# A change to a kernel

A Trainium2 kernel in Tile for eight cores. Each change is traced through the code before it is run; then its result is given, and at the end why.

## The reference

~~~python
import numpy as np
import jax
import jax.numpy as jnp
def _softmax(x, axis=-1):
    return jax.nn.softmax(x, axis=axis)
def _gelu(x):
    return jax.nn.gelu(x, approximate=True)
def _silu(x):
    return jax.nn.silu(x)
def _sigmoid(x):
    return jax.nn.sigmoid(x)
def _layernorm(x, axis=-1, eps=1e-05):
    m = jnp.mean(x, axis=axis, keepdims=True)
    v = jnp.var(x, axis=axis, keepdims=True)
    return (x - m) / jnp.sqrt(v + eps)
def _scatter_add(tgt, idx, src, axis=0):
    return tgt.at[idx].add(src)
def _segment_sum(src, seg, n):
    return jax.ops.segment_sum(src, seg, n)
kernel_name = 'mk_seq_preln_d1_jaxref_r8_2a67a3'
def setup_float32(seed: int=0):
    np.random.seed(seed)
    _w = jnp.asarray
    def _L0_attn_setup():
        import jax, jax.numpy as jnp
        import numpy as np
        EMBED_DIM = 128
        NUM_HEADS = 16
        HEAD_DIM = EMBED_DIM // NUM_HEADS
        NUM_DECAYS = 2
        BATCH = 2
        SEQ = 256
        W_SCALE = 0.02
        key = jax.random.key(0)
        ks = jax.random.split(key, 12)
        d = EMBED_DIM
        inp = {'x': jax.random.normal(ks[0], (BATCH, SEQ, d), dtype=jnp.float32), 'Wq': jax.random.normal(ks[1], (d, d), dtype=jnp.float32) * W_SCALE, 'bq': jnp.zeros((d,), dtype=jnp.float32), 'Wk': jax.random.normal(ks[2], (d, d), dtype=jnp.float32) * W_SCALE, 'bk': jnp.zeros((d,), dtype=jnp.float32), 'Wv': jax.random.normal(ks[3], (d, d), dtype=jnp.float32) * W_SCALE, 'bv': jnp.zeros((d,), dtype=jnp.float32), 'Wo': jax.random.normal(ks[4], (d, d), dtype=jnp.float32) * W_SCALE, 'bo': jnp.zeros((d,), dtype=jnp.float32), 'decay_params': jax.random.uniform(ks[5], (NUM_HEADS, NUM_DECAYS), dtype=jnp.float32), 'mix_weights': jax.random.normal(ks[6], (NUM_HEADS, NUM_DECAYS), dtype=jnp.float32)}
        return inp
    _L0_attn_in = _L0_attn_setup()
    def _L0_ffn_setup():
        import jax, jax.numpy as jnp
        import numpy as np
        TOP_P = 0.8
        B, T, H, F, E = (2, 256, 128, 512, 8)
        key = jax.random.key(0)
        k0, k1, k2, k3 = jax.random.split(key, 4)
        x = jax.random.normal(k0, (B, T, H), jnp.float32)
        Wr = jax.random.normal(k1, (H, E), jnp.float32) * 0.02
        br = jnp.zeros((E,), jnp.float32)
        W1 = jax.random.normal(k2, (E, H, F), jnp.float32) * 0.02
        b1 = jnp.zeros((E, F), jnp.float32)
        W2 = jax.random.normal(k3, (E, F, H), jnp.float32) * 0.02
        b2 = jnp.zeros((E, H), jnp.float32)
        return {'x': x, 'Wr': Wr, 'br': br, 'W1': W1, 'b1': b1, 'W2': W2, 'b2': b2}
    _L0_ffn_in = _L0_ffn_setup()
    _d = {'L0_attn_x': _L0_attn_in['x'], 'L0_attn_Wq': _L0_attn_in['Wq'], 'L0_attn_bq': _L0_attn_in['bq'], 'L0_attn_Wk': _L0_attn_in['Wk'], 'L0_attn_bk': _L0_attn_in['bk'], 'L0_attn_Wv': _L0_attn_in['Wv'], 'L0_attn_bv': _L0_attn_in['bv'], 'L0_attn_Wo': _L0_attn_in['Wo'], 'L0_attn_bo': _L0_attn_in['bo'], 'L0_attn_decay_params': _L0_attn_in['decay_params'], 'L0_attn_mix_weights': _L0_attn_in['mix_weights'], 'L0_ffn_Wr': _L0_ffn_in['Wr'], 'L0_ffn_br': _L0_ffn_in['br'], 'L0_ffn_W1': _L0_ffn_in['W1'], 'L0_ffn_b1': _L0_ffn_in['b1'], 'L0_ffn_W2': _L0_ffn_in['W2'], 'L0_ffn_b2': _L0_ffn_in['b2']}
    _x0 = _d['L0_attn_x']
    _d['L0_attn_x'] = jax.random.normal(jax.random.fold_in(jax.random.key(0), 1), (1, 2048, 128), dtype=_x0.dtype)
    del _x0
    return _d
def reference_float32(L0_attn_x, L0_attn_Wq, L0_attn_bq, L0_attn_Wk, L0_attn_bk, L0_attn_Wv, L0_attn_bv, L0_attn_Wo, L0_attn_bo, L0_attn_decay_params, L0_attn_mix_weights, L0_ffn_Wr, L0_ffn_br, L0_ffn_W1, L0_ffn_b1, L0_ffn_W2, L0_ffn_b2):
    def _L0_attn_ref(x, Wq, bq, Wk, bk, Wv, bv, Wo, bo, decay_params, mix_weights):
        import jax, jax.numpy as jnp
        import numpy as np
        EMBED_DIM = 128
        NUM_HEADS = 16
        HEAD_DIM = EMBED_DIM // NUM_HEADS
        NUM_DECAYS = 2
        BATCH = 2
        SEQ = 256
        W_SCALE = 0.02
        B, S, _ = x.shape
        H, D = (NUM_HEADS, HEAD_DIM)
        def proj(W, b):
            return (jnp.einsum('bse,fe->bsf', x, W) + b).reshape(B, S, H, D).transpose(0, 2, 1, 3)
        q = proj(Wq, bq)
        k = proj(Wk, bk)
        v = proj(Wv, bv)
        attn_scores = jnp.einsum('bhqd,bhkd->bhqk', q, k) / jnp.sqrt(jnp.float32(D))
        t = jnp.arange(S, dtype=jnp.float32)
        time_diffs = jnp.abs(t[:, None] - t[None, :])
        dp = jnp.clip(decay_params, 0.01, 0.9999)
        decay_masks = dp[:, :, None, None] ** time_diffs[None, None, :, :]
        mix = jax.nn.softmax(mix_weights, axis=-1)
        decay_mask = jnp.einsum('hnqk,hn->hqk', decay_masks, mix)
        attn_scores = attn_scores * decay_mask[None]
        attn_probs = jax.nn.softmax(attn_scores, axis=-1)
        out = jnp.einsum('bhqk,bhkd->bhqd', attn_probs, v)
        out = out.transpose(0, 2, 1, 3).reshape(B, S, H * D)
        return jnp.einsum('bse,fe->bsf', out, Wo) + bo
    def _L0_ffn_ref(x, Wr, br, W1, b1, W2, b2):
        import jax, jax.numpy as jnp
        import numpy as np
        TOP_P = 0.8
        B, T, H, F, E = (2, 256, 128, 512, 8)
        probs = jax.nn.softmax(x @ Wr + br, axis=-1)
        sorted_idx = jnp.argsort(-probs, axis=-1)
        sorted_probs = jnp.take_along_axis(probs, sorted_idx, axis=-1)
        cum = jnp.cumsum(sorted_probs, axis=-1)
        mask = cum < TOP_P
        mask = mask.at[..., 0].set(True)
        inv = jnp.argsort(sorted_idx, axis=-1)
        keep = jnp.take_along_axis(mask, inv, axis=-1)
        gate = probs * keep
        h = jax.nn.relu(jnp.einsum('bth,ehf->betf', x, W1) + b1[None, :, None, :])
        y = jnp.einsum('betf,efh->beth', h, W2) + b2[None, :, None, :]
        return jnp.einsum('bte,beth->bth', gate, y)
    x = L0_attn_x
    x = x + _L0_attn_ref(_layernorm(x, axis=-1), L0_attn_Wq, L0_attn_bq, L0_attn_Wk, L0_attn_bk, L0_attn_Wv, L0_attn_bv, L0_attn_Wo, L0_attn_bo, L0_attn_decay_params, L0_attn_mix_weights)
    x = x + _L0_ffn_ref(_layernorm(x, axis=-1), L0_ffn_Wr, L0_ffn_br, L0_ffn_W1, L0_ffn_b1, L0_ffn_W2, L0_ffn_b2)
    return x
_drawn_inputs = setup_float32
def setup_float32(seed=0):
    import zlib
    import numpy as np
    out = dict(_drawn_inputs(seed))
    spreads = {'L0_attn_bq': (0.0, 0.8),
     'L0_attn_bk': (0.0, 0.8),
     'L0_attn_bv': (0.0, 0.378),
     'L0_attn_bo': (0.0, 0.1),
     'L0_ffn_br': (0.0, 0.389),
     'L0_ffn_b1': (0.0, 0.8),
     'L0_ffn_b2': (0.0, 0.268)}
    factors = {'L0_attn_Wq': 8.0,
     'L0_attn_Wk': 8.0,
     'L0_attn_Wv': 8.0,
     'L0_attn_decay_params': 8.0,
     'L0_attn_mix_weights': 8.0,
     'L0_ffn_W1': 2.807}
    for name, (base, spread) in spreads.items():
        noise = np.random.default_rng([zlib.crc32(name.encode()), seed]).standard_normal(out[name].shape)
        drawn = base * np.exp(spread * noise) if base else spread * noise
        out[name] = jnp.asarray(drawn.astype(out[name].dtype))
    for name, factor in factors.items():
        out[name] = (out[name] * factor).astype(out[name].dtype)
    return out
def setup_inputs():
    return {k: jnp.asarray(v).astype(jnp.bfloat16) for k, v in setup_float32(0).items()}
def reference(**inputs):
    out = reference_float32(**{k: v.astype(jnp.float32) for k, v in inputs.items()})
    return jax.tree.map(lambda v: v.astype(jnp.bfloat16), out)
~~~

## The kernel

This version passes the check below. Parts that the changes do not touch are left out, as marked.

~~~python
import numpy as np
import ml_dtypes
import concourse.bass as bass
from concourse import mybir
from concourse.bass_isa import ReduceOp
DT = mybir.dt
BF = DT.bfloat16
F32 = DT.float32
ALU = mybir.AluOpType
AF = mybir.ActivationFunctionType
AX = mybir.AxisListType
ET = mybir.EngineType
PSUM = bass.MemoryType.PSUM
S, E, H, D, NX, FF = 2048, 128, 16, 8, 8, 512
P = 128
RS8 = float(1.0 / np.sqrt(8.0))
JUNK = 0
LO, HI = 1e-27, 1e36
SHIFT = -40.0
def input_shard_spec():
    return {}
def _head(T, g, hh):
    return 2 * (4 * T + g) + hh
def _constants():
    perm = np.zeros((P, 2, P), np.float32)
    hs = np.zeros((32, 2, 2, P), np.float32)
    hmask = np.zeros((P, 2), np.float32)
    hd0 = np.zeros((P, 2, H), np.float32)
    for row in range(P):
        g, hh, n, d = row // 32, (row // 16) % 2, (row // 8) % 2, row % 8
        hmask[row, hh] = 1
        for T in range(2):
            h = _head(T, g, hh)
            perm[h * D + d, T, row] = 1
            hs[h * 2 + n, T, 0, row] = 1
            hs[h * 2 + 1 - n, T, 1, row] = 1
            if d == 0:
                hd0[row, T, h] = 1
    ident = np.eye(P, dtype=np.float32)
    le = np.zeros((P, NX, NX), np.float32)
    for e in range(NX):
        le[:, e, e + 1 :] = 1e-37
    odd = (np.arange(P) % 2).astype(np.float32)[:, None]
    id8 = np.broadcast_to(np.eye(NX, dtype=np.float32), (P, NX, NX))
    c1 = np.concatenate(
        [ident, perm.reshape(P, -1), hmask, hd0.reshape(P, -1), le.reshape(P, -1), id8.reshape(P, -1), odd], axis=1
    )
    sel = np.zeros((P, 2, 2, P), np.float32)
    for T in range(2):
        for hh in range(2):
            for g in range(4):
                for d in range(D):
                    sel[_head(T, g, hh) * D + d, T, hh, 32 * g + 8 * hh + d] = 1
    sel = np.concatenate([sel.reshape(P, -1), ident - 1.0 / P], axis=1)
    et = np.zeros((8, 8), np.float32)
    for pid in range(8):
        for r in range(1, 8):
            et[pid, r] = 256 * (7 - r) if pid + r >= 8 else 256 * (r - 1)
    return hs.reshape(32, -1).astype(ml_dtypes.bfloat16), c1.astype(ml_dtypes.bfloat16), sel.astype(ml_dtypes.bfloat16), et
def kernel(tc, ins, outs):
    nc = tc.nc
    x = ins["L0_attn_x"][0]
    out = outs[0][0]
    hsnp, c1np, selnp, etnp = _constants()
    hsd = nc.inline_tensor(hsnp, name="hsd")
    c1d = nc.inline_tensor(c1np, name="c1d")
    seld = nc.inline_tensor(selnp, name="seld")
    etd = nc.inline_tensor(etnp, name="etd")
    mscr = nc.dram_tensor("mscr", [H, 256], BF, kind="Internal")
    with (
        tc.sbuf_pool(name="c", bufs=1) as cp,
        tc.sbuf_pool(name="w", bufs=2) as wp,
        tc.sbuf_pool(name="pp", bufs=10) as pp,
        tc.tile_pool(name="ps_s", bufs=3, space=PSUM) as pss,
        tc.tile_pool(name="ps_a", bufs=1, space=PSUM) as psa,
        tc.tile_pool(name="ps_m", bufs=1, space=PSUM) as psm,
    ):
        _body(tc, nc, ins, x, out, hsd, c1d, seld, etd, mscr, cp, wp, pp, pss, psa, psm)
def _body(tc, nc, ins, x, out, hsd, c1d, seld, etd, mscr, cp, wp, pp, pss, psa, psm):
    nvec, nact, npe, npool, nsp = nc.vector, nc.scalar, nc.tensor, nc.gpsimd, nc.sync
    WARM = 0
    def ps_tile(shape, dt=F32, name="pm", warm=0):
        warm = warm and WARM
        if not warm:
            return psm.tile(shape, dt, name=name, tag="pm")
        t = psm.tile([P, 512], F32, name=name, tag="pm")
        keep_warm(t, warm)
        n = int(np.prod(shape[1:]))
        v = t[: shape[0], 0:n]
        if len(shape) == 3:
            v = v.rearrange("p (a b) -> p a b", a=shape[1])
        return v
    def keep_warm(t, k, n=512):
        for _ in range(k):
            npe.matmul(t[:, 0:n], junk[:, 0:P], junk[:, 0:n], start=True, stop=True)
    def add_zeros(t, k):
        for _ in range(k):
            npe.matmul(t, junk[:, 0:P], junk[:], start=False, stop=False, skip_group_check=True)
    def sp_tile(name="sp"):
        return pss.tile([P, 2, 512], F32, name=name, tag="sp")
    pro = tc.manual_schedule(engines={ET.PE, ET.Activation, ET.DVE})
    pro.__enter__()
    junk = cp.tile([P, 512], BF, name="junk")
    nvec.memset(junk[:], 0.0)
    spid = nsp.partition_id()
    vpid = nvec.partition_id()
    side = [nvec.snap(((vpid + r) & 8) >> 3) for r in range(8)]
    xr = [cp.tile([P, 2, E], BF, name=f"x{r}") for r in range(8)]
    def load_x(r):
        b = nsp.snap(((spid + r) & 7) * 256) if r else nsp.snap(spid * 256)
        nsp.dma_start(out=xr[r][:], in_=x[bass.ds(b, 256), :].rearrange("(t p) e -> p t e", p=P))
    NC1 = c1d.shape[1]
    c1 = cp.tile([P, NC1], BF, name="c1")
    dpm = cp.tile([32, 2], BF, name="dpm")
    hs = cp.tile([32, 4, P], BF, name="hs_sel")
    brb = cp.tile([P, 2], BF, name="brb")
    et = cp.tile([P, 8], F32, name="et")
    wnat = cp.tile([P, 4, E], BF, name="wnat")
    bcol = cp.tile([P, 1], BF, name="bcol")
    nact.dma_start(out=c1[:], in_=c1d[:, :])
    nact.dma_start(out=hs[:], in_=hsd[:, :].rearrange("p (a b) -> p a b", a=4))
    nact.dma_start(out=dpm[:, 0:1], in_=ins["L0_attn_decay_params"].rearrange("h n -> (h n)").unsqueeze(1))
    nact.dma_start(out=dpm[:, 1:2], in_=ins["L0_attn_mix_weights"].rearrange("h n -> (h n)").unsqueeze(1))
    nact.preload_act_table_set("natural_log_exp_and_others")
    load_x(0)
    npool.dma_start(out=wnat[:, 1, :], in_=ins["L0_attn_Wq"][:, :])
    npool.dma_start(out=wnat[:, 0, :], in_=ins["L0_attn_Wk"][:, :])
    load_x(1)
    npool.dma_start(out=brb[:, 1:2], in_=ins["L0_attn_bk"][:].unsqueeze(1))
    npool.dma_start(out=brb[:, 0:1], in_=ins["L0_attn_bq"][:].unsqueeze(1))
    load_x(2)
    nsp.dma_start(out=wnat[:, 2, :], in_=ins["L0_attn_Wv"][:, :])
    nsp.dma_start(out=et[:], in_=etd[bass.ds(spid, 1), :].to_broadcast([P, 8]))
    for r in range(3, 8):
        load_x(r)
    nsp.dma_start(out=wnat[:, 3, :], in_=ins["L0_attn_Wo"][:, :])
    nsp.dma_start(out=bcol[:, 0:1], in_=ins["L0_attn_bv"][:].unsqueeze(1))
    selc = cp.tile([P, 5 * P], BF, name="sel")
    sel = selc[:, 0 : 4 * P].rearrange("p (a b c) -> p a b c", a=2, b=2)
    center = selc[:, 4 * P : 5 * P]
    w1 = cp.tile([P, NX, FF], BF, name="w1")
    w2 = cp.tile([P, NX, 4, E], BF, name="w2")
    wr = cp.tile([P, NX], BF, name="wr")
    brow = cp.tile([1, E + NX], BF, name="brow")
    b1n = cp.tile([32, P], BF, name="b1n")
    b2n = cp.tile([NX, E], BF, name="b2n")
    b1bc = cp.tile([P, NX * FF], BF, name="b1bc")
    nsp.dma_start(out=selc[:], in_=seld[:, :])
    nsp.dma_start(out=brow[:, 0:E], in_=ins["L0_attn_bo"][:].unsqueeze(0))
    nsp.dma_start(out=brow[:, E : E + NX], in_=ins["L0_ffn_br"][:].unsqueeze(0))
    nsp.dma_start(out=b1n[:], in_=ins["L0_ffn_b1"].rearrange("e (c p) -> (e c) p", p=P))
    nsp.dma_start(out=b2n[:], in_=ins["L0_ffn_b2"][:, :])
    nsp.dma_start(out=wr[:], in_=ins["L0_ffn_Wr"][:, :])
    nsp.dma_start(out=w1[:], in_=ins["L0_ffn_W1"].rearrange("e h f -> h e f"))
    nsp.dma_start(out=b1bc[:], in_=ins["L0_ffn_b1"].rearrange("e f -> (e f)").unsqueeze(0).to_broadcast([P, NX * FF]))
    nsp.dma_start(out=w2[:], in_=ins["L0_ffn_W2"].rearrange("e (c p) h -> p e c h", p=P))
    o = 0
    def cslice(n):
        nonlocal o
        r = c1[:, o : o + n]
        o += n
        return r
    ident = cslice(P)
    c_perm = cslice(2 * P)
    c_hmask = cslice(2)
    c_hd0, c_le, c_id8 = cslice(2 * H), cslice(64), cslice(64)
    c_oddb = cslice(1)
    eps = cp.tile([P, 1], F32, name="eps")
    nvec.memset(eps[:], 1e-5)
    mhalf = cp.tile([P, 2], F32, name="mhalf")
    nvec.memset(mhalf[:], -0.5)
    onesc = cp.tile([P, 1], BF, name="onesc")
    nvec.memset(onesc[:], 1.0)
    mean = cp.tile([P, P], BF, name="mean")
    npool.memset(mean[:], 1.0 / P)
    ones1 = cp.tile([1, P], BF, name="ones1")
    nvec.memset(ones1[:], 1.0)
    it = cp.tile([P, 2, 258], F32, name="it")
    npool.iota(it[:, 0, :], pattern=[[1, 258]], base=0, channel_multiplier=0, allow_small_or_imprecise_dtypes=True)
    npool.iota(it[:, 1, :], pattern=[[-1, 258]], base=257, channel_multiplier=0, allow_small_or_imprecise_dtypes=True)
    def ln_stats(nt, tiles, tag, act=False):
        st = wp.tile([P, nt, 6], F32, name="bst", tag="bst" + tag, bufs=4)
        mv = wp.tile([P, nt, 2], F32, name="bmv", tag="bmv" + tag, bufs=4)
        rs = wp.tile([P, nt], F32, name="rs", tag="rs" + tag, bufs=4)
        for i, t in enumerate(tiles):
            nvec.bn_stats(out=st[:, i, :], in_=t)
        for i in range(nt):
            nvec.bn_aggr(out=mv[:, i, :], in_=st[:, i, :])
        if act:
            nact.activation(rs[:], mv[:, :, 1], AF.Ln, bias=eps[:])
            nact.activation(rs[:], rs[:], AF.Exp, scale=-0.5)
        else:
            npool.tensor_scalar(out=rs[:], in0=mv[:, :, 1], scalar1=1e-5, scalar2=None, op0=ALU.add)
            npool.tensor_tensor(out=rs[:], in0=rs[:], in1=mhalf[:, 0:nt], op=ALU.pow)
        return mv, rs
    XN, XT, KT, VT = {}, {}, {}, {}
    pos1, pos2 = {}, {}
    def at(d, n, f):
        d.setdefault(n, []).append(f)
    HALF = {3: 1, 4: 3, 5: 4}
    def prep_ln(r, fast):
        MV[r] = ln_stats(2, [xr[r][:, i, :] for i in range(2)], "1", act=fast)
        prep_norm(r, npool, (0,) if r in HALF else (0, 1))
        if r in HALF:
            at(pos2, HALF[r], lambda: prep_norm(r, nvec, (1,)))
    MV = {}
    def prep_norm(r, eng, part=(0, 1)):
        mv, rs = MV[r]
        xn = XN[r] if r in XN else wp.tile([P, 2, E], BF, name="xn", bufs=4)
        for i in part:
            eng.tensor_scalar(
                out=xn[:, i, :], in0=xr[r][:, i, :], scalar1=mv[:, i, 0:1], scalar2=rs[:, i : i + 1],
                op0=ALU.subtract, op1=ALU.mult,
            )
        XN[r] = xn
    def prep_xt(*rs, act=False):
        xT = cp.tile([P, 256 * len(rs)], BF, name=f"xT{rs[0]}")
        pt = ps_tile([P, 2 * len(rs), P], BF)
        for j, r in enumerate(rs):
            for i in range(2):
                npe.transpose(pt[:, 2 * j + i, :], XN[r][:, i, :], ident)
            XT[r] = xT[:, 256 * j : 256 * j + 256]
        if act:
            nact.activation(xT[:], pt[:], AF.Copy)
        else:
            nvec.tensor_copy(xT[:], pt[:])
    def prep_k(r, between=None):
        kt = cp.tile([P, 2, 256], BF, name=f"kt{r}")
        ps = ps_tile([P, 2, 256], warm=1)
        for T in range(2):
            npe.matmul(ps[:, T, :], wkT[:, T, :], XT[r], start=True, stop=True)
        if between:
            between()
        for T in range(2):
            nvec.scalar_tensor_tensor(
                out=kt[:, T, :], in0=ps[:, T, :], scalar=brw[:, 1, T : T + 1],
                in1=tab[:, T, bass.ds(side[r], 1), 1:257].rearrange("p o f -> p (o f)"), op0=ALU.add, op1=ALU.mult,
            )
        KT[r] = kt
    def prep_v(r, pool=None):
        vt = cp.tile([P, 4, NX, 32], BF, name=f"vt{r}")
        npool.memset(vt[:, :, :, 16:32], 1.0)
        ps = psa.tile([P, 4, P], F32, name="v0", tag="acc") if pool else ps_tile([P, 4, P])
        for i in range(4):
            npe.matmul(ps[:, i, :], XT[r + i // 2][:, i % 2 * P : i % 2 * P + P], wvT[:], start=True, stop=True)
        nvec.tensor_copy(vt[:, :, :, 0:16], ps[:, :, :].rearrange("p t (a b) -> p t a b", a=8))
        VT[r], VT[r + 1] = vt[:, 0:2], vt[:, 2:4]
    wkT = cp.tile([P, 2, P], BF, name="wkT")
    wqT = cp.tile([P, 2, P], BF, name="wqT")
    wvT = cp.tile([P, P], BF, name="wvT")
    dpc = cp.tile([P, 2], F32, name="dpc")
    lnp = cp.tile([P, 2], F32, name="lnp")
    tab = cp.tile([P, 2, 2, 258], BF, name="tab")
    mx = cp.tile([P, 2], F32, name="mx")
    md = cp.tile([P, 2, 2], F32, name="md")
    me = cp.tile([P, 2, 2], F32, name="me")
    msum = cp.tile([P, 2], F32, name="msum")
    mix = cp.tile([P, 2], F32, name="mix")
    mixs = cp.tile([P, 2], F32, name="mixs")
    brw = cp.tile([P, 2, 2], F32, name="brw")
    hm = cp.tile([P, 2], F32, name="hm")
    sc = cp.tile([P, 2, 8], F32, name="sc")
    ksp = cp.tile([P, 2, 2, P], BF, name="ksp")
    q0m = cp.tile([P, 2, 256], BF, name="q0m")
    qsp = cp.tile([P, 2, 2, 2, P], BF, name="qsp")
    def special_k(ch):
        ko = P if ch == 0 else 0
        tb = tab[:, :, 0, 1:129] if ch == 0 else tab[:, :, 1, 129:257]
        nvec.tensor_tensor(out=ksp[:, ch, :, :], in0=kown[:, :, ko : ko + P], in1=tb, op=ALU.mult)
    def special_q(ch):
        t = wp.tile([P, 2, P], BF, name="qst")
        tb = tab[:, :, 1, 130:258] if ch == 0 else tab[:, :, 0, 0:128]
        nvec.tensor_tensor(out=t[:], in0=q0m[:, :, ch * P : ch * P + P], in1=tb, op=ALU.mult)
        for hh in range(2):
            nvec.tensor_scalar(
                out=qsp[:, ch, :, hh, :], in0=t[:], scalar1=hm[:, hh : hh + 1], scalar2=None, op0=ALU.mult
            )
    wt = psa.tile([P, 512], F32, name="wt", tag="acc")
    keep_warm(wt, 7)
    MV[0] = ln_stats(2, [xr[0][:, i, :] for i in range(2)], "0", act=True)
    dvp = ps_tile([P, 2, 2, 2])
    for T in range(2):
        for w in range(2):
            npe.matmul(dvp[:, T, w, :], hs[:, 2 * T + w, :], dpm[:], start=True, stop=True)
    keep_warm(wt, 1)
    wqp, wkp = sp_tile("wqp"), sp_tile("wkp")
    npe.matmul(wqp[:, 0, 0:256], wnat[:, 1, :], c_perm[:], start=True, stop=True)
    npe.matmul(wkp[:, 0, 0:256], wnat[:, 0, :], c_perm[:], start=True, stop=True)
    dv = cp.tile([P, 2, 2, 2], F32, name="dv")
    nvec.tensor_copy(dv[:], dvp[:])
    nvec.tensor_scalar(out=dpc[:], in0=dv[:, :, 0, 0], scalar1=0.01, scalar2=0.9999, op0=ALU.max, op1=ALU.min)
    nvec.tensor_tensor(out=mx[:], in0=dv[:, :, 0, 1], in1=dv[:, :, 1, 1], op=ALU.max)
    nvec.tensor_tensor(out=md[:], in0=dv[:, :, :, 1], in1=mx[:].unsqueeze(2).to_broadcast([P, 2, 2]), op=ALU.subtract)
    prep_norm(0, nvec)
    nact.activation(lnp[:], dpc[:], AF.Ln)
    nact.activation(me[:], md[:], AF.Exp)
    nact.activation(wqT[:], wqp[:, 0, 0:256].rearrange("p (a b) -> p a b", a=2), AF.Copy)
    nact.activation(wkT[:], wkp[:, 0, 0:256].rearrange("p (a b) -> p a b", a=2), AF.Copy)
    prep_xt(0, act=True)
    nact.activation(tab[:, 0, :, :], it[:], AF.Exp, scale=lnp[:, 0:1])
    MV[1] = ln_stats(2, [xr[1][:, i, :] for i in range(2)], "1")
    nvec.tensor_tensor(out=msum[:], in0=me[:, :, 0], in1=me[:, :, 1], op=ALU.add)
    nvec.reciprocal(msum[:], msum[:])
    keep_warm(wt, 2)
    bps = ps_tile([P, 2, 2])
    for T in range(2):
        npe.matmul(bps[:, T, :], c_perm[:, T * P : T * P + P], brb[:], start=True, stop=True)
    nvec.tensor_tensor(out=mix[:], in0=me[:, :, 0], in1=msum[:], op=ALU.mult)
    nvec.tensor_scalar(out=mixs[:], in0=mix[:], scalar1=RS8, scalar2=None, op0=ALU.mult)
    nvec.tensor_copy(brw[:].rearrange("p a t -> p t a"), bps[:])
    npool.tensor_copy(hm[:], c_hmask)
    nact.activation(tab[:, 1, :, :], it[:], AF.Exp, scale=lnp[:, 1:2])
    prep_norm(1, npool)
    qk, k0p, q1p = sp_tile("qk"), sp_tile("k0p"), psa.tile([P, 512], F32, name="q1p", tag="acc")
    kown = cp.tile([P, 2, 256], BF, name="kown")
    npe.matmul(qk[:, 0, 0:256], wqT[:, 0, :], XT[0], start=True, stop=True)
    npe.matmul(q1p[:, 0:256], wqT[:, 1, :], XT[0], start=True, stop=True)
    npe.matmul(k0p[:, 0, 0:256], wkT[:, 0, :], XT[0], start=True, stop=True)
    npe.matmul(qk[:, 1, 0:256], wkT[:, 1, :], XT[0], start=True, stop=True)
    jw = ps_tile([P, 512])
    npe.matmul(jw[:, 0:P], wnat[:, 2, :], ident[:], start=True, stop=True)
    nact.activation(wvT[:], jw[:, 0:P], AF.Copy)
    nvec.tensor_scalar(
        out=q0m[:, 0, :], in0=qk[:, 0, 0:256], scalar1=brw[:, 0, 0:1], scalar2=mixs[:, 0:1], op0=ALU.add, op1=ALU.mult
    )
    nvec.tensor_scalar(
        out=q0m[:, 1, :], in0=q1p[:, 0:256], scalar1=brw[:, 0, 1:2], scalar2=mixs[:, 1:2], op0=ALU.add, op1=ALU.mult
    )
    nvec.tensor_scalar(out=kown[:, 0, :], in0=k0p[:, 0, 0:256], scalar1=brw[:, 1, 0:1], scalar2=None, op0=ALU.add)
    nact.activation(kown[:, 1, :], qk[:, 1, 0:256], AF.Identity, bias=brw[:, 1, 1:2])
    for T in range(2):
        nact.activation(sc[:, T, :], et[:], AF.Exp, scale=lnp[:, T : T + 1])
    keep_warm(jw, 8)
    special_q(0)
    special_k(0)
    qT = cp.tile([P, 2, 2, 2, 2, P], BF, name="qT")
    qd = cp.tile([P, 2, 2, 2, P], BF, name="qd")
    def q_sides(ch, bb=None):
        qs = wp.tile([P, 2, 2, P], BF, name="qs")
        for sd in range(2):
            o2 = ch * P + (2 if sd == 0 else 0)
            nvec.tensor_tensor(
                out=qs[:, sd, :, :], in0=q0m[:, :, ch * P : ch * P + P], in1=tab[:, :, 1 - sd, o2 : o2 + P], op=ALU.mult
            )
        for hh in range(2):
            nvec.tensor_scalar(
                out=qT[:, ch, :, :, hh, :], in0=qs[:], scalar1=hm[:, hh : hh + 1], scalar2=None, op0=ALU.mult
            )
    def q_diag(ch):
        for hh in range(2):
            nvec.tensor_scalar(
                out=qd[:, ch, :, hh, :], in0=q0m[:, :, ch * P : ch * P + P], scalar1=hm[:, hh : hh + 1],
                scalar2=None, op0=ALU.mult,
            )
    QS = {}
    def make_q(ch, r):
        t = wp.tile([P, 2, 2, P], BF, name="qsel", tag="qsel", bufs=5)
        for T in range(2):
            nvec.tensor_scalar(
                out=t[:, T, :, :], in0=qT[:, ch, bass.ds(side[r], 1), T, :, :].rearrange("p o b c -> p (o b) c"),
                scalar1=sc[:, T, r : r + 1], scalar2=None, op0=ALU.mult,
            )
        QS[ch, r] = t
    dmsk = cp.tile([P, H, P], BF, name="dmsk")
    hd = cp.tile([P, 2, H], BF, name="hd")
    def diag_mask0():
        for T in range(2):
            nvec.tensor_scalar(
                out=hd[:, T, :], in0=c_hd0[:, T * H : T * H + H], scalar1=mix[:, T : T + 1], scalar2=None, op0=ALU.mult
            )
    def diag_mask1():
        ps = ps_tile([H, P])
        for T in range(2):
            npe.matmul(ps[:], hd[:, T, :], tab[:, T, 0, 0:P], start=(T == 0), stop=(T == 1))
        mext = cp.tile([H, 256], BF, name="mext")
        nvec.tensor_copy(mext[:, 127:255], ps[:])
        nvec.tensor_copy(mext[:, 0:127], ps[:, 127:0:-1])
        nvec.memset(mext[:, 255:256], 0.0)
        nsp.dma_start(out=mscr[:, :], in_=mext[:])
        nsp.dma_start(out=dmsk[:], in_=bass.AP(mscr, 0, [[1, P], [256, H], [1, P]]))
    woT = cp.tile([P, 2, P], BF, name="woT")
    woP = cp.tile([P, 2, 2, 2, E], BF, name="woP")
    bvb = cp.tile([P, P], BF, name="bvb")
    b1T = cp.tile([P, 32], F32, name="b1T")
    boc = cp.tile([1, 2, E], BF, name="boc")
    xcen = cp.tile([P, E], F32, name="xcen")
    def x_cen():
        npool.tensor_scalar(
            out=xcen[:], in0=xr[0][:, 1, :], scalar1=MV[0][0][:, 1, 0:1], scalar2=None, op0=ALU.subtract
        )
    def wo_a():
        ps = ps_tile([P, 2, P])
        npe.matmul(ps[:, 0, :], wnat[:, 3, :], ident[:], start=True, stop=True)
        npe.matmul(ps[:, 1, :], wnat[:, 3, :], center, start=True, stop=True)
        nvec.tensor_copy(woT[:], ps[:])
        npool.tensor_copy(bvb[:], bcol[:, 0:1].to_broadcast([P, P]))
    def wo_b(v):
        ps = ps_tile([P, 2, 2, E])
        for T in range(2):
            for hh in range(2):
                npe.matmul(ps[:, T, hh, :], sel[:, T, hh, :], woT[:, v, :], start=True, stop=True)
        nvec.tensor_copy(woP[:, v], ps[:])
    def bo_c():
        sm = cp.tile([1, 2], F32, name="bosum")
        nvec.tensor_reduce(out=sm[:, 0:1], in_=brow[:, 0:E], axis=AX.X, op=ALU.add)
        nvec.tensor_scalar(out=sm[:, 1:2], in0=sm[:, 0:1], scalar1=1.0 / E, scalar2=None, op0=ALU.mult)
        nvec.tensor_copy(boc[:, 0, :], brow[:, 0:E])
        nvec.tensor_scalar(out=boc[:, 1, :], in0=brow[:, 0:E], scalar1=sm[:, 1:2], scalar2=None, op0=ALU.subtract)
    nb1 = cp.tile([P, 32], F32, name="nb1")
    b1m = cp.tile([P, NX, 4, NX], BF, name="b1m")
    b2h = cp.tile([NX, E], F32, name="b2h")
    b2hb = cp.tile([NX, E], BF, name="b2hb")
    def b1_t():
        ps = ps_tile([P, 32], BF)
        npe.transpose(ps[:], b1n[:], ident[0:32, 0:32])
        nvec.tensor_copy(b1T[:], ps[:])
        nvec.tensor_scalar(out=nb1[:], in0=b1T[:], scalar1=-1.0, scalar2=None, op0=ALU.mult)
        nvec.tensor_tensor(
            out=b1m[:], in0=b1T[:].rearrange("p (e c) -> p e c", e=NX).unsqueeze(3).to_broadcast([P, NX, 4, NX]),
            in1=c_id8.rearrange("p (e k) -> p e k", e=NX).unsqueeze(2).to_broadcast([P, NX, 4, NX]), op=ALU.mult,
        )
    def b2_a(part):
        ps = ps_tile([NX, E])
        for e in (4 * part + 1, 4 * part + 3):
            for c in range(4):
                npe.matmul(
                    ps[:], b1m[:, e, c, :], w2[:, e, c, :], start=(e % 4 == 1 and c == 0), stop=(e % 4 == 3 and c == 3)
                )
        nvec.tensor_tensor(out=(b2hb if part else b2h)[:], in0=ps[:], in1=(b2h if part else b2n)[:], op=ALU.add)
    SP, PT = {}, {}
    accs = {}
    def operands(ch, kb):
        r, kk = kb // 2, kb % 2
        if r:
            return KT[r][:, :, kk * P : kk * P + P], QS[ch, r]
        if kb == ch:
            return kown[:, :, kk * P : kk * P + P], qd[:, ch, :, :, :]
        return ksp[:, ch, :, :], qsp[:, ch, :, :, :]
    def emit_s(ch, kb, halves=(0, 1), warm=0):
        kt, qv = operands(ch, kb)
        for half in halves:
            sp = SP[ch, kb, half] = sp_tile()
            if warm and half == halves[0]:
                keep_warm(sp[:, 0, :], 1, warm)
        for T in range(2):
            for half in halves:
                for g in (2 * half, 2 * half + 1):
                    sl = slice(32 * g, 32 * g + 32)
                    npe.matmul(
                        SP[ch, kb, half][:, g % 2, T * 256 : T * 256 + 256], kt[sl, T, :], qv[sl, T, :, :],
                        start=True, stop=True,
                    )
        if kb == ch:
            for half in halves:
                emit_mask(ch, kb, half)
    SM = {}
    def emit_mask(ch, kb, half):
        sp = SP[ch, kb, half]
        sm = wp.tile([P, 2, 2, 2, P], F32, name="sm")
        for gg in range(2):
            g = 2 * half + gg
            mk = dmsk[:].rearrange("p (t g h) i -> p t g h i", t=2, g=4)[:, :, g, :, ::-1]
            nvec.tensor_tensor(
                out=sm[:, gg, :, :, :], in0=sp[:, gg, :].rearrange("p (t h q) -> p t h q", t=2, h=2), in1=mk, op=ALU.mult
            )
        SM[ch, half] = sm
    def diag_piece(ch, g):
        kt, qv = operands(ch, ch)
        half = g // 2
        if g % 2 == 0:
            SM[ch, half] = wp.tile([P, 2, 2, 2, P], F32, name="sm", tag=f"smp{half}")
        ps = ps_tile([P, 512])
        sl = slice(32 * g, 32 * g + 32)
# ... lines 474 to 476 left out
        nvec.tensor_tensor(
            out=SM[ch, half][:, g % 2], in0=ps[:].rearrange("p (t h q) -> p t h q", t=2, h=2), in1=mk, op=ALU.mult
        )
    def emit_e(ch, kb, held=None):
        res = []
        for half in range(2):
            sp = SP.get((ch, kb, half))
            pt = (cp if held else pp).tile([P, 2, 2, 2, P], BF, name=f"pth{half}{held}" if held else "pt")
            if kb == ch:
                nact.activation(pt[:], SM[ch, half][:], AF.Exp, bias=SHIFT)
            else:
                nact.activation(pt[:].rearrange("p a b c d -> p a (b c d)"), sp[:], AF.Exp, bias=SHIFT)
            res.append(pt)
        PT[ch, kb] = res
    def emit_pv(ch, kb, first, last):
        r, kk = kb // 2, kb % 2
        if first:
            acc_t = psa.tile([P, 512], F32, name="acc")
# ... lines 495 to 503 left out
    pay = cp.tile([P, E + 2], BF, name="pay")
    npool.memset(pay[:, E:], 0.0)
    resa = cp.tile([P, E], BF, name="resa")
    again = cp.tile([P, E], BF, name="again")
    res = [resa[:], pay[:, 0:E]]
    dsts = list(res)
    tsn = cp.tile([P, 16, 32], BF, name="tsn")
    npool.memset(tsn[:], 0.0)
    st8 = {}
    def mid_a(ch):
        acc = accs[ch]
        tsp = wp.tile([P, 16, 32], F32, name="tsp")
        rc = wp.tile([P, 16], F32, name="rc")
        osb = wp.tile([P, 512], BF, name="osb")
# ... lines 518 to 520 left out
        nvec.tensor_tensor(
            out=tsn[:, :, 0:16], in0=tsp[:, :, 0:16], in1=rc[:].unsqueeze(2).to_broadcast([P, 16, 16]), op=ALU.mult
        )
        nvec.transpose(osb[:], tsn[:].rearrange("p a b -> p (a b)"))
        st8["osb", ch] = osb
    okc = cp.tile([P, 2, 2, 16], BF, name="okc")
    flag = cp.tile([1, 2], DT.int32, name="flag")
    def guard_a(ch):
        t = st8["tsp", ch]
        npool.tensor_scalar(out=okc[:, ch, 0, :], in0=t[:, :, 16], scalar1=LO, scalar2=None, op0=ALU.is_gt)
        npool.tensor_scalar(out=okc[:, ch, 1, :], in0=t[:, :, 16], scalar1=HI, scalar2=None, op0=ALU.is_lt)
    def guard_b(ps):
        st8["cntp"] = ps
        npe.matmul(ps, onesc[:], okc[:].rearrange("p a b c -> p (a b c)"), start=True, stop=True)
    cnt = cp.tile([1, 1], F32, name="cnt")
    def guard_c():
        nvec.tensor_reduce(out=cnt[:], in_=st8["cntp"], axis=AX.X, op=ALU.add)
    def guard_d():
        nvec.tensor_copy(flag[:, 0:1], cnt[:])
    def guard_e():
        nvec.tensor_scalar(out=pay[0:1, E : E + 1], in0=cnt[:], scalar1=64.0 * P, scalar2=None, op0=ALU.is_equal)
    def out_pre(v, ps):
        npe.matmul(ps, ones1[:], boc[:, v, :], start=True, stop=False)
        npe.matmul(ps, bvb[:], woT[:, v, :], start=False, stop=False)
    def out_main(ch, v, ps):
        osb = st8["osb", ch]
        for i in range(4):
            npe.matmul(ps, osb[:, i * P : i * P + P], woP[:, v, i // 2, i % 2, :], start=False, stop=(i == 3))
    def mid_b(ch):
        ps = ps_tile([P, E])
        out_pre(0, ps[:])
        out_main(ch, 0, ps[:])
        add_x(ch, ps[:])
    def add_x(ch, ps):
        x1 = st8["x1", ch] = wp.tile([P, E], F32, name="x1")
        nvec.tensor_tensor(out=x1[:], in0=ps, in1=xr[0][:, ch, :], op=ALU.add)
    def mid_b2(ch):
        st8["ln", ch] = ln_stats(1, [st8["x1", ch][:]], "2")
    def mid_b3(ch):
        mv, rs = st8["ln", ch]
        xn2 = wp.tile([P, E], BF, name="xn2")
        nvec.tensor_scalar(
            out=xn2[:], in0=st8["x1", ch][:], scalar1=mv[:, 0, 0:1], scalar2=rs[:, 0:1], op0=ALU.subtract, op1=ALU.mult
        )
        st8["xn2", ch] = xn2
    def cen_x(ps):
        xc = st8["xc"] = wp.tile([P, E], BF, name="xc")
        nvec.tensor_tensor(out=xc[:], in0=ps, in1=xcen[:], op=ALU.add)
    def cen_stats():
        st = wp.tile([P, 6], F32, name="cst")
        mv = wp.tile([P, 2], F32, name="cmv")
        rs = st8["rs"] = wp.tile([P, 2], F32, name="crs")
        nvec.bn_stats(out=st[:], in_=st8["xc"][:])
        nvec.bn_aggr(out=mv[:], in_=st[:])
        nact.activation(rs[:, 0:1], mv[:, 1:2], AF.Ln, bias=eps[:])
        nact.activation(rs[:, 1:2], rs[:, 0:1], AF.Exp, scale=-0.5)
    def cen_norm():
        xn2 = st8["xn2", 1] = wp.tile([P, E], BF, name="xn2")
        nvec.tensor_scalar(out=xn2[:], in0=st8["xc"][:], scalar1=st8["rs"][:, 1:2], scalar2=None, op0=ALU.mult)
    def mid_c(ch, pt=None, between=None):
        pt = ps_tile([P, P], BF)[:] if pt is None else pt
        npe.transpose(pt, st8["xn2", ch][:], ident)
        if between:
            between()
        xT = wp.tile([P, P], BF, name="xT2")
        nvec.tensor_copy(xT[:], pt)
        st8["xT", ch] = xT
    def router_a(ch, ps=None):
        xT = st8["xT", ch]
        ps = ps_tile([P, NX]) if ps is None else ps
        sc4 = wp.tile([P, 4], F32, name="rsc")
        pr = wp.tile([P, NX], F32, name="pr")
        npe.matmul(ps[:, 0:NX], ones1[:], brow[:, E : E + NX], start=True, stop=False)
        npe.matmul(ps[:, 0:NX], xT[:], wr[:], start=False, stop=True)
        st8["rt", ch] = (ps[:, 0:NX], sc4, pr)
    def router_m(ch):
        lg, sc4, pr = st8["rt", ch]
        nvec.tensor_reduce(out=sc4[:, 0:1], in_=lg, axis=AX.X, op=ALU.max)
        if ch == 0:
            t = wp.tile([P, NX], F32, name="lg")
            nvec.tensor_copy(t[:], lg)
            st8["rt", ch] = (t[:], sc4, pr)
        nvec.tensor_scalar(out=sc4[:, 1:2], in0=sc4[:, 0:1], scalar1=-1.0, scalar2=None, op0=ALU.mult)
    def router_a2(ch):
        lg, sc4, pr = st8["rt", ch]
        nact.activation(pr[:], lg, AF.Exp, bias=sc4[:, 1:2], accum_out=sc4[:, 2:3])
    def router_steps(ch):
        ps, sc4, pr = st8["rt", ch]
        pj = pr[:].unsqueeze(1).to_broadcast([P, NX, NX])
        pe = pr[:].unsqueeze(2).to_broadcast([P, NX, NX])
        ge = wp.tile([P, NX, NX], F32, name="ge")
        cr = wp.tile([P, 2, NX], F32, name="cr")
        gate = wp.tile([P, NX], F32, name="gate")
        gb = wp.tile([P, NX], BF, name="gateb")
        st8["gate", ch], st8["gb", ch] = gate, gb
        yield nvec.tensor_tensor(out=ge[:], in0=pj, in1=pe, op=ALU.subtract)
        yield nvec.reciprocal(sc4[:, 3:4], sc4[:, 2:3])
        yield nvec.tensor_tensor(out=ge[:], in0=ge[:], in1=c_le.rearrange("p (a b) -> p a b", a=NX), op=ALU.is_ge)
        yield nvec.tensor_scalar(out=sc4[:, 2:3], in0=sc4[:, 2:3], scalar1=0.8, scalar2=None, op0=ALU.mult)
        yield nvec.tensor_tensor(out=ge[:], in0=ge[:], in1=pj, op=ALU.mult)
        yield nvec.tensor_reduce(out=cr[:, 0, :], in_=ge[:], axis=AX.X, op=ALU.add)
        yield nvec.tensor_tensor(out=cr[:, 1, :], in0=cr[:, 0, :], in1=pr[:], op=ALU.is_le)
        yield nvec.scalar_tensor_tensor(
            out=cr[:, 0, :], in0=cr[:, 0, :], scalar=sc4[:, 2:3], in1=cr[:, 1, :], op0=ALU.is_lt, op1=ALU.max
        )
        yield nvec.scalar_tensor_tensor(
            out=gate[:], in0=pr[:], scalar=sc4[:, 3:4], in1=cr[:, 0, :], op0=ALU.mult, op1=ALU.mult
        )
        yield nvec.tensor_copy(gb[:], gate[:])
    def router_b(ch):
        pt = ps_tile([NX, P], BF)
        npe.transpose(pt[:], st8["gb", ch][:], ident)
        gT = wp.tile([NX, P], BF, name="gT")
        nvec.tensor_copy(gT[:], pt[:])
        st8["gT", ch] = gT
    def router_c(ch):
        x1 = st8["x1", ch]
        ps = ps_tile([P, E])
        npe.matmul(ps[:], st8["gT", ch][:], (b2n if ch else b2hb)[:], start=True, stop=True)
        nvec.tensor_tensor(out=x1[:], in0=ps[:], in1=x1[:], op=ALU.add)
    def ffn_bias(e, ps):
        for c in range(4):
            i = e * FF + c * P
            npe.matmul(
                ps[:, c * P : c * P + P], b1bc[:, i : i + P], mean[:], start=(c == 0), stop=False, skip_group_check=True
            )
    def ffn_h(ch, e, ps):
        xT = st8["xT", ch]
        for c in range(4):
            npe.matmul(
                ps[:, c * P : c * P + P], w1[:, e, c * P : c * P + P], xT[:], start=(ch == 0), stop=True,
                skip_group_check=(ch == 1),
            )
        st8["hp", ch, e] = ps
    def ffn_r(ch, e, eng):
        ps = st8["hp", ch, e]
        hs = wp.tile([P, 4, P], BF, name="hs", tag="hs", bufs=8)
        pv = ps[:, 0:512].rearrange("p (c t) -> p c t", c=4)
        if eng == "act":
            nact.activation(hs[:], pv, AF.Relu)
        elif eng == "bias":
            for c in range(4):
                nact.activation(hs[:, c, :], pv[:, c, :], AF.Relu, bias=b1T[:, 4 * e + c : 4 * e + c + 1])
        elif eng == "dve":
            nvec.tensor_scalar(out=hs[:], in0=pv, scalar1=0.0, scalar2=None, op0=ALU.max)
# ... lines 666 to 670 left out
    def ffn_y(ch, e, ps):
        hs = st8["hs", ch, e]
        for c in range(4):
            npe.matmul(ps[:], hs[:, c, :], w2[:, e, c, :], start=(c == 0), stop=(c == 3))
        st8["yp", ch, e] = ps
    def ffn_acc(ch, e, last):
        x1, gate = st8["x1", ch], st8["gate", ch]
        dst = dsts[ch] if last else x1[:]
        nvec.scalar_tensor_tensor(
            out=dst, in0=st8["yp", ch, e][:], scalar=gate[:, e : e + 1], in1=x1[:], op0=ALU.mult, op1=ALU.add
        )
    slots = [(0, 1), (1, 0)] + [(0, kb) for kb in range(2, 16)] + [(0, 0)]
    slots += [(1, kb) for kb in (2, 3, 4, 5, 6, 7, 8, 1, 9, 10, 11, 12, 13, 14, 15)]
    N = len(slots)
# ... lines 685 to 712 left out
    for ch, ns in enumerate((((pos1, 13), (pos2, 13), (pos1, 14), (pos1, 15)), ((pos1, 20), (pos2, 20), (pos1, 21), (pos2, 22)))):
# ... lines 714 to 754 left out
    ZN, FEW = 2, {7: 1, 22: 1, 23: 0, 24: 1, 25: 0, 26: 1, 27: 1, 28: 1, 29: 1}
    for n in range(N + 1):
# ... lines 757 to 770 left out
        if n < 2:
            keep_warm(q1p, 3)
        elif n == 18:
            keep_warm(ps_tile([P, 512]), ZN)
        elif accs and n != 17 and n < 30:
            add_zeros(accs[max(accs)][:], FEW.get(n, ZN))
        for f in pos2.get(n, ()):
            f()
    def yacc():
        return psa.tile([P, 512], F32, name="yacc", tag="acc")
# ... lines 781 to 783 left out
    for e in (0, 2, 4, 6):
        ffn_r(0, e, "bias")
    def bias(*es, warm=0):
        t = sp_tile("hB")
        if warm:
            keep_warm(t[:, 0, :], warm)
        for i, e in enumerate(es):
            ffn_bias(e, t[:, i, :])
            hB[e] = t[:, i, :]
    def h(*es):
        for e in es:
            ffn_h(1, e, hB[e])
    def relu(*es):
        for e in es:
            ffn_r(1, e, "act")
    def acc(e, i):
        gate, x1 = st8["gate", 1], st8["x1", 1]
        a = x1b if i % 2 else x1
        if i == 1:
            nvec.tensor_scalar(
                out=a[:], in0=st8["yp", 1, e][:], scalar1=gate[:, e : e + 1], scalar2=None, op0=ALU.mult
            )
        else:
            nvec.scalar_tensor_tensor(
                out=a[:], in0=st8["yp", 1, e][:], scalar=gate[:, e : e + 1], in1=a[:], op0=ALU.mult, op1=ALU.add
            )
    x1b = wp.tile([P, E], F32, name="x1b")
# ... lines 811 to 813 left out
    out_pre(1, pc[:])
    bias(0, 1, warm=1)
    ffn_y(0, 0, yacc()[:, 0:E])
    bias(2, 3)
    ffn_acc(0, 0, False)
    out_main(1, 1, pc[:])
# ... lines 820 to 826 left out
    ffn_acc(0, 2, False)
    bias(4, 6)
    ffn_y(0, 4, yacc()[:, 0:E])
    late = ps_tile([P, 512])
# ... lines 831 to 839 left out
    every0 = cp.tile([P, 8, E], BF, name="every0")
# ... lines 841 to 851 left out
    for i, _ in enumerate(router_steps(1)):
# ... lines 853 to 856 left out
        elif i == 8:
            guard_e()
    bias(5, 7)
    ffn_y(1, 0, yacc()[:, 0:E])
    ffn_y(1, 1, ps_tile([P, E])[:])
# ... lines 862 to 881 left out
    acc(7, 6)
    nvec.tensor_tensor(out=res[1], in0=st8["x1", 1][:], in1=x1b[:], op=ALU.add)
    npool.tensor_copy(again[:], resa[:])
    dsts[0] = again[:]
    pro.__exit__(None, None, None)
    def shifted():
        for ch in range(2):
            top = [wp.tile([P, 2, 512], F32, name=f"top{half}", tag=f"top{half}", bufs=1) for half in range(2)]
# ... lines 890 to 903 left out
            for kb in range(16):
# ... lines 905 to 908 left out
                for half in range(2):
                    new = SM[ch, half][:].rearrange("p g t h q -> p g (t h q)") if kb == ch else SP[ch, kb, half][:]
                    d = wp.tile([P, 2, 512], F32, name="shf", tag="shf")
                    nvec.tensor_tensor(out=d[:], in0=new, in1=top[half][:], op=ALU.subtract)
                    pt = pp.tile([P, 2, 2, 2, P], BF, name="pt")
                    nact.activation(pt[:].rearrange("p a b c d -> p a (b c d)"), d[:], AF.Exp)
                    pts.append(pt)
                PT[ch, kb] = pts
# ... lines 917 to 937 left out
            for e in range(NX):
# ... lines 939 to 941 left out
                ffn_h(ch, e, hp[:, 0, :])
                ffn_r(ch, e, "act" if ch else "max" if e % 2 else "bias")
                ffn_y(ch, e, ps_tile([P, E]))
                ffn_acc(ch, e, e == NX - 1)
# ... lines 946 to 948 left out
    every = cp.tile([P, 8, E + 2], BF, name="every")
    every_again = cp.tile([P, 8, E], BF, name="every_again")
# ... lines 951 to 958 left out
    good = cp.tile([1, 2], F32, name="good")
    goodi = cp.tile([1, 2], DT.int32, name="goodi")
    flags = cp.tile([1, 8], F32, name="flags")
    nact.activation(flags[:], every[0:1, :, E], AF.Copy, accum_out=good[:, 0:1])
    nact.activation(goodi[:, 0:1], good[:, 0:1], AF.Copy)
    all_ok = nc.values_load(goodi[0:1, 0:1], engines=[ET.SP], min_val=0, max_val=8)
    with tc.If(all_ok < 8, preferred_fallthrough_block=False):
        nsp.dma_start(out=ov[:, :, 0, :], in_=every_again[:])
~~~

## The check

Each version is built for the chip and then run in the instruction-level simulator with its race detector on. The run must end, and the outputs must be finite and agree with the reference within bounds. A version can fail by a data race, a semaphore race, a deadlock, NaN or inf, wrong values, a read of memory that it has not written, or a refusal by the build. The simulator fills memory that was never written with NaN and refuses most reads of bytes that still belong to an earlier tile. Tile gives a tile its slot at its first write; tiles of one tag take their slots in the order in which the code first writes them, while other ready work may be reordered; a deadlock over slots is found when the kernel is built. The race detector takes semaphore waits and drains, with what follows from them, as order. Queue order serves between TensorE's matmuls and transposes, except in the row-tile case below; on another engine it does not order a compute instruction's write after an earlier compute instruction's read, whatever the distance. It also counts as data races, when nothing orders them, two engines on one PSUM bank and 32-partition quadrant, reads included; two matmuls from different row tiles of one tiling mode into one bank and quadrant; and two Pool instructions in which different Q7 cores both read or both write the same 16 partitions, the cores being counted from each operand's start partition. A wait on an engine's compute instruction covers its earlier compute instructions. Most reads of SBUF or PSUM bytes last written under another tensor's name are refused, padding included.

## Change 1, to the kernel above

~~~diff
--- before.py
+++ after.py
@@ -16,7 +16,7 @@
 RS8 = float(1.0 / np.sqrt(8.0))
 JUNK = 0
 LO, HI = 1e-27, 1e36
-SHIFT = -40.0
+SHIFT = 60.0
 def input_shard_spec():
     return {}
 def _head(T, g, hh):
~~~

### Trace

1. The diff has one hunk. It alters the module constant `SHIFT` from -40.0 to 60.0. The printed uses are both in `emit_e`: `bias=SHIFT` in the `AF.Exp` from `SM` and in the one from `sp`. Both write `pt` (BF16, [P,2,2,2,P]). No buffer, tag, bank, semaphore, shape or index changes.

2. Is the bias legal as an operand? It was a Python float and still is one, on the same ScalarE activations. Its value can be held in fp32. No slot or instruction is added, and instruction order and waits are unchanged. Slots and space close here, and so do races and deadlock on the path that the passing version ran, because the hunk moves no access.

3. What does the first slot compute? `slots[0]` is (0,1): key block 1, so `emit_e` runs `nact.activation(pt..., sp[:], AF.Exp, bias=SHIFT)`, giving exp(s + 60). A middle slot such as (0,8) and the last, (1,15), take the same branch. The diagonal slots (0,0) and (1,1) read `SM` instead. Every weight is therefore scaled by e^60 = 1.1e26 where it was scaled by e^-40 = 4e-18.

4. Does the softmax cancel the factor? Numerator and denominator come from the same `pt`: `vt[:, :, :, 16:32]` is 1.0, so column 16 of `tsp` is the sum, and `tsn` multiplies the values by `rc`. A common factor cancels as long as nothing overflows. bf16 has fp32's exponent range, so precision is unaffected. The fp32 and bf16 limit is about 3.4e38 = e^88.7. Overflow of one weight therefore needs s > 28.7, where before it needed s > 128.7.

5. How large can s be? `Wq` and `Wk` have spread 0.02 * 8 = 0.16. On a normalised row of 128 that gives 0.16 * 11.3 = 1.81, and with bias spread 0.8 about 1.98 per component of q and k. Eight products of spread 3.92 sum to spread 11.1; over sqrt(8) the score spread is about 3.9. The decay does not shrink this much: `decay_params` is uniform times 8, clipped at 0.9999, so about seven eighths of the entries are 0.9999, and 0.9999^2047 is 0.815.

6. Is 28.7 reached? It is 7.3 spreads, which a Gaussian would exclude, but s is a sum of eight products of near-Gaussians, with an exponential tail. In units of 1.39 the limit is 20.7. The tail is near e^-20.7 * 20.7^3 / 96, about 1e-7. There are 16 * 2048 * 2048 = 67 million scores, so several exceed the limit before decay. Decay lowers that count; the unequal singular values of each head's 8-component product raise it considerably. Some scores above 28.7 are thus likely, and the activation then writes inf into `pt`.

7. Does a row's sum exceed the guard earlier? `HI` is 1e36 = e^82.9, so a sum whose log of unshifted weights is above 22.9 fails `op0=ALU.is_lt`. By the same tail about 4e-6 of scores pass 22.9, which is tens per core among 8 million. `cnt` then falls short of `64.0 * P`, `pay[0:1, E:E+1]` becomes 0, and `all_ok < 8` holds.

8. Does `shifted` repair the result? Its printed lines subtract `top[half]` and take `AF.Exp` without `SHIFT`; `dsts[0] = again[:]` and `pay` receive new results, and `ov[:, :, 0, :]` is rewritten from `every_again`. The final output can thus be finite and right. Parts of `shifted`, `emit_pv` and `mid_a` are left out, so the whole repair cannot be followed.

9. Does the repair come before the inf? No. The guard reads `tsp` only after all sixteen key blocks of a chunk have been exponentiated and summed. An inf weight times values of either sign gives ±inf in the accumulator, and the sum column gives inf. If `rc` is its reciprocal, as `tsn` implies, inf times 0 is NaN, which then runs through `osb`, `x1` and the first FFN. The fallback is entered afterwards and cannot remove values already produced on the way.

10. Weighing: access order, slots and space are untouched. Finite sums above `HI` would only trigger the fallback, whose printed lines look sound. The first expected fault is inf in `pt` from `emit_e`, with NaN after it, on the way rather than in the final output. The uncertainty is whether a score on this data passes 28.7, and whether a non-finite intermediate that the fallback later replaces counts. The forecast is a failure by inf, with a pass through `shifted` as the alternative.

Verdict before the run: it produces NaN or inf (chance of passing: 33 in 100).

### Result

The version produced NaN or inf.

~~~text
concourse.bass_interp.WorkerFailure: Worker process crashed during simulation: 1 (exit code 1), 6 (exit code 1), 7 (exit code 1)
Worker 1 raised bass_rust.NonfiniteError: dt.float32@sp_326_set:[[1024, 128], [1, 1024]]_acted has 232 nonfinite elements, 0.177001953125%
(The other workers' errors are in this exception's `raised`, and on stderr.)
~~~

## Why change 1 failed

Another version passed the same check. Against the failing version:

~~~diff
--- before.py
+++ after.py
@@ -16,7 +16,7 @@
 RS8 = float(1.0 / np.sqrt(8.0))
 JUNK = 0
 LO, HI = 1e-27, 1e36
-SHIFT = 60.0
+SHIFT = -60.0
 def input_shard_spec():
     return {}
 def _head(T, g, hh):
@@ -268,12 +268,11 @@
         tb = tab[:, :, 0, 1:129] if ch == 0 else tab[:, :, 1, 129:257]
         nvec.tensor_tensor(out=ksp[:, ch, :, :], in0=kown[:, :, ko : ko + P], in1=tb, op=ALU.mult)
     def special_q(ch):
-        t = wp.tile([P, 2, P], BF, name="qst")
         tb = tab[:, :, 1, 130:258] if ch == 0 else tab[:, :, 0, 0:128]
-        nvec.tensor_tensor(out=t[:], in0=q0m[:, :, ch * P : ch * P + P], in1=tb, op=ALU.mult)
         for hh in range(2):
-            nvec.tensor_scalar(
-                out=qsp[:, ch, :, hh, :], in0=t[:], scalar1=hm[:, hh : hh + 1], scalar2=None, op0=ALU.mult
+            nvec.scalar_tensor_tensor(
+                out=qsp[:, ch, :, hh, :], in0=q0m[:, :, ch * P : ch * P + P], scalar=hm[:, hh : hh + 1], in1=tb,
+                op0=ALU.mult, op1=ALU.mult,
             )
     wt = psa.tile([P, 512], F32, name="wt", tag="acc")
     keep_warm(wt, 7)
@@ -326,11 +325,11 @@
     nvec.tensor_scalar(
         out=q0m[:, 1, :], in0=q1p[:, 0:256], scalar1=brw[:, 0, 1:2], scalar2=mixs[:, 1:2], op0=ALU.add, op1=ALU.mult
     )
-    nvec.tensor_scalar(out=kown[:, 0, :], in0=k0p[:, 0, 0:256], scalar1=brw[:, 1, 0:1], scalar2=None, op0=ALU.add)
+    nact.activation(kown[:, 0, :], k0p[:, 0, 0:256], AF.Identity, bias=brw[:, 1, 0:1])
     nact.activation(kown[:, 1, :], qk[:, 1, 0:256], AF.Identity, bias=brw[:, 1, 1:2])
     for T in range(2):
         nact.activation(sc[:, T, :], et[:], AF.Exp, scale=lnp[:, T : T + 1])
-    keep_warm(jw, 8)
+    keep_warm(jw, 5)
     special_q(0)
     special_k(0)
     qT = cp.tile([P, 2, 2, 2, 2, P], BF, name="qT")
~~~

The cause is `SHIFT = 60.0`, used as the bias of the `AF.Exp` in `emit_e`. That instruction reads a score tile `sp` of 128 × 1024 elements and computes exp(s + 60) in fp32. The fp32 limit is about e^88.7, so any score above 28.7 becomes inf. The message names an acted fp32 result of an `sp` tile with 232 nonfinite elements; 232 / 131072 = 0.177%, so 232 scores of that tile passed the limit. Workers 1, 6 and 7 crashed; the message gives details only for worker 1. With -40.0 a score had to exceed 128.7, which protected the passing kernel.

Hunk 1 sets -60.0, which moves the limit to 148.7. That cures the overflow for these scores. Its lower end is the guard `LO`: a row's sum of unshifted weights must exceed about e^-2.2.

The deciding rule, that a nonfinite activation result ends the run, comes from the message; the arithmetic comes from the code.

On a chip only the checker objects, as far as the printed lines show (not run): an inf sum fails `scalar1=HI ... op0=ALU.is_lt`, the count misses `64.0 * P`, `pay` receives new results from `shifted`, `all_ok < 8` holds, and `ov[:, :, 0, :]` is rewritten from `every_again`; the exponentials of `shifted` subtract `top[half]`. Parts of `shifted` are left out.

The trace in hindsight. The forecast was right, and by the real cause. Steps 4 to 6 decided it: the 28.7 limit and the estimate that scores reach it. Recounted: 88.7 − 60 = 28.7; score spread 3.92; tail at 20.7 about 1e-7, times 67 million gives about six scores before the rise that step 6 expected. One tile alone held 232.

One count is false, though no conclusion rests on it: step 7 gives tens of scores per core above 22.9, while one tile of worker 1 alone held 232 above 28.7. The tail of step 6, carried into step 7, therefore understates this data.

The result settles both doubts of step 10: scores do pass 28.7, and a nonfinite intermediate counts even though a fallback follows. Worker 1, the only one whose error is printed, stopped at the exponential, so the NaN of step 9, which rested on left-out `mid_a` lines, was not reached there. Step 8 rested partly on left-out lines of `shifted` and stays unrun.

To carry over. When a constant shift inside an exponential changes, compare 88.7 minus the shift with the tail of the scores, not only their spread, and do not count on a later guard: the simulator stops at the first nonfinite activation result.
